# A change to a kernel

A Trainium2 kernel in Tile for eight cores. Each change is traced through the code before it is run; then its result is given, and at the end why.

## The inputs

From the reference program:

~~~python
kernel_name = 'mk_vit_tower_d1_tok_img768_r4_a7be16'
~~~

The reference program's inputs, by name, type and shape, before any split over the cores:

~~~text
x: bfloat16 [64, 3, 224, 224]
L0_tok_ln1_g: bfloat16 [768]
L0_tok_ln1_b: bfloat16 [768]
L0_tok_W: bfloat16 [768, 192]
L0_tok_b: bfloat16 [192]
L0_tok_ln2_g: bfloat16 [192]
L0_tok_ln2_b: bfloat16 [192]
L0_attn_w_qkv: bfloat16 [576, 192]
L0_attn_b_qkv: bfloat16 [576]
L0_attn_w_proj: bfloat16 [192, 192]
L0_attn_b_proj: bfloat16 [192]
L0_ffn_ln1_g: bfloat16 [192]
L0_ffn_ln1_b: bfloat16 [192]
L0_ffn_in_w: bfloat16 [576, 192]
L0_ffn_in_b: bfloat16 [576]
L0_ffn_out_w: bfloat16 [192, 192]
L0_ffn_out_b: bfloat16 [192]
L0_ffn_mlp_w1: bfloat16 [192, 768]
L0_ffn_mlp_b1: bfloat16 [768]
L0_ffn_mlp_w2: bfloat16 [768, 192]
L0_ffn_mlp_b2: bfloat16 [192]
L0_ffn_ln2_g: bfloat16 [192]
L0_ffn_ln2_b: bfloat16 [192]
L0_ffn_gate_w: bfloat16 [4, 192]
L0_ffn_gate_b: bfloat16 [4]
L0_ffn_exp_w1: bfloat16 [4, 192, 768]
L0_ffn_exp_b1: bfloat16 [4, 768]
L0_ffn_exp_w2: bfloat16 [4, 768, 192]
L0_ffn_exp_b2: bfloat16 [4, 192]
~~~

## The kernel

This version passes the check below.

~~~python
from itertools import chain
from concourse import mybir
from concourse.masks import make_identity
F32 = mybir.dt.float32
BF = mybir.dt.bfloat16
ALU = mybir.AluOpType
ACTF = mybir.ActivationFunctionType
NG = 2
NT = 7
P = 112
D = 192
GC = NT * P
EPS = 1e-5
LO, HI = 1e-30, 1e30
CHUNKS = ((0, 4), (4, 3))
def input_shard_spec():
    return {"x": (("core_a", "core_b", "hbm"), None, None, None)}
class Kern:
    def __init__(self, tc, ins, outs):
        self.tc, self.nc, self.ins, self.out = tc, tc.nc, ins, outs[0]
    def tile(self, shape, dt, name):
        return self.const.tile(shape, dt, name=name)
    def padded(self, shape, name, ones=False, eng=None):
        t = self.tile(shape, BF, name)
        flat = t[96:128].rearrange("p a b c -> p (a b c)" if len(shape) == 4 else "p a b -> p (a b)" if len(shape) == 3 else "p a b c d -> p (a b c d)")
        (eng or self.nc.vector).memset(flat.bitcast(F32), 0.0)
        if ones:
            flat = t[96:97, 1].rearrange("p a b -> p (a b)") if len(shape) == 4 else t[96:97, 1]
            (eng or self.nc.vector).memset(flat.bitcast(mybir.dt.uint32), 0x3F803F80)
        return t
    def mm(self, shape, dt, name):
        return self.pmm.tile(shape, dt, name=name, tag="mm")
    def load_x(self, g, X):
        for b in range(4):
            for wh in range(2):
                for c in range(3):
                    src = self.ins["x"][4 * g + b, c, :, wh * P:wh * P + P].rearrange("(h q) w -> h q w", q=16)
                    lo = 56 * wh + 14 * b
                    turn = (self.nc.sync, self.nc.gpsimd, self.nc.sync, self.nc.gpsimd, self.nc.sync, self.nc.scalar)
                    eng = (self.nc.gpsimd if c == 1 else self.nc.sync) if g else self.nc.gpsimd if b and 3 * wh + c == 4 else turn[3 * wh + c]
                    eng.dma_start(out=X[lo:lo + 14, g, c], in_=src)
    def row_bcast(self, name, n=P):
        t = self.tile([n, D], BF, name=f"bc_{name}")
        self.nc.gpsimd.dma_start(out=t[:], in_=self.ins[name][None, :].to_broadcast([n, D]))
        return t
    def setup_a(self):
        nc, ins = self.nc, self.ins
        self.wtg = self.hp.tile([128, 2, 6, D], BF, name="wtg", tag="hT")
        wt = self.wtg[:, 0]
        nc.scalar.dma_start(out=wt.rearrange("r (ph c) e -> r ph c e", ph=2),
                            in_=ins["L0_tok_W"][:, :].rearrange("(ph r c) e -> r ph c e", ph=2, c=3))
        self.g1 = self.tile([128, 6], BF, "g1")
        self.b1 = self.tile([128, 6], BF, "b1")
        for t, n in ((self.g1, "L0_tok_ln1_g"), (self.b1, "L0_tok_ln1_b")):
            nc.scalar.dma_start(out=t[:].rearrange("r (ph c) -> r ph c", ph=2),
                                in_=ins[n][:].rearrange("(ph r c) -> r ph c", ph=2, c=3))
        self.ident = self.tile([128, 128], BF, "ident")
        make_identity(nc, self.ident[:])
        self.ones = self.tile([128, 128], BF, "ones")
        nc.vector.memset(self.ones[:], 1.0)
        self.mhalf = self.tile([P, NT], F32, "mhalf")
        nc.vector.memset(self.mhalf[:], -0.5)
        self.eps = self.tile([P, 1], F32, "eps")
        nc.vector.memset(self.eps[:], EPS)
        junk = self.tile([P, 1], F32, "junk")
        nc.scalar.activation(out=junk[:], in_=self.eps[:], func=ACTF.Sqrt)
    def setup(self):
        nc, ins = self.nc, self.ins
        wt, wg, g1, b1 = self.wtg[:, 0], self.wtg[:, 1], self.g1, self.b1
        nc.vector.tensor_tensor(out=wg, in0=wt, in1=g1[:].unsqueeze(2).to_broadcast([128, 6, D]), op=ALU.mult)
        b1bc = self.work.tile([128, 6, P], BF, name="b1bc", tag="xk")
        nc.vector.tensor_copy(out=b1bc[:], in_=b1[:].unsqueeze(2).to_broadcast([128, 6, P]))
        ps = self.mm([128, 2, D], F32, "ps_c")
        for i in range(6):
            nc.tensor.matmul(ps[:, 0, :], lhsT=self.ones[:], rhs=wg[:, i, :], start=i == 0, stop=i == 5)
        for i in range(6):
            nc.tensor.matmul(ps[:P, 1, :], lhsT=b1bc[:, i, :], rhs=wt[:, i, :], start=i == 0, stop=i == 5)
        cs = self.tmp.tile([128, D], F32, name="cs")
        nc.scalar.mul(cs[:], ps[:, 0, :], 1.0 / 768)
        self.wc = self.tile([128, 6, D + 1], BF, "wc")
        nc.vector.tensor_tensor(out=self.wc[:, :, 0:D], in0=wg, in1=cs[:].unsqueeze(1).to_broadcast([128, 6, D]), op=ALU.subtract)
        nc.vector.memset(self.wc[:, :, D:D + 1], 1.0)
        self.cbc = self.tile([P, D], F32, "cbc")
        nc.vector.tensor_copy(out=self.cbc[:], in_=ps[:P, 1, :])
        hot = self.mm([128, 512], F32, "hot")
        rhs = self.wtg[:].rearrange("p a b c -> p (a b c)")
        for i in range(14):
            nc.tensor.matmul(hot[:], lhsT=self.ones[:], rhs=rhs[:, 0:512], start=True, stop=True)
        self.turn = 0
        self.wqk = [self.padded([128, 2, 2, 12, 16], f"wqk{l}") for l in range(2)]
        self.wv = [self.padded([128, 2, 12, 16], f"wv{l}") for l in range(2)]
        self.wpt = [self.padded([128, 2, D], f"wpt{l}") for l in range(2)]
        self.xTs = [self.padded([128, 2, GC], f"xT{i}", True, None if i < 2 else nc.gpsimd) for i in range(3)]
        self.ks = [self.padded([128, 2, GC], f"k{i}", eng=nc.gpsimd if i == 0 else None) for i in range(2)]
        for i, t in enumerate(self.ks):
            (nc.vector if i else nc.gpsimd).memset(t[96:97].rearrange("p a b -> p (a b)").bitcast(mybir.dt.uint32), 0x3F803F80)
        self.recs = self.tile([128, 2 * NG * 4, 2, 12], F32, "recs")
        self.qm = [self.xp.tile([128, 2, 6, GC], BF, name="qm0", tag="X")]
        self.zt = self.tile([128, 294], BF, "zt")
        nc.gpsimd.memset(self.zt[:96].bitcast(F32), 0.0)
        nc.gpsimd.memset(self.zt[96:128].bitcast(mybir.dt.uint32), 0xC300C300)
    def pads(self):
        nc = self.nc
        self.aTs = [self.padded([128, 2, NT * 2, 56], f"aT{i}", True, nc.gpsimd) for i in range(2)]
        self.gw = self.padded([128, 2, 4], "gw", eng=nc.gpsimd)
        self.w1 = self.padded([128, 2, 5, 768], "w1", eng=nc.gpsimd)
        self.tri = self.tile([P, NT, 4, 4], F32, "tri")
        nc.gpsimd.memset(self.tri[:], 0.0)
        for e in range(1, 4):
            self.last = nc.gpsimd.memset(self.tri[:, :, e, 0:e], 1.0).ins
    def clear_queries(self, qm):
        for m in range(2):
            self.nc.sync.dma_start(out=qm[:, m].rearrange("p b c -> p (b c)").rearrange("p (r f) -> p r f", f=294),
                                   in_=self.zt[:].unsqueeze(1).to_broadcast([128, 16, 294]))
    def load_attn(self, l):
        nc, ins = self.nc, self.ins
        wq, wp = (("L0_attn_w_qkv", "L0_attn_w_proj"), ("L0_ffn_in_w", "L0_ffn_out_w"))[l - 1]
        stage = self.pp.tile([97, 2112], BF, name=f"stage{l}", tag="pt")
        nat = stage[:96, 0:1152].rearrange("r (a k) -> r a k", a=6)
        natp = stage[:96, 1152:1536].rearrange("r (a k) -> r a k", a=2)
        bt = stage[96:97, 1536:2112]
        nc.sync.dma_start(out=nat, in_=ins[wq][:, :].rearrange("(a r) k -> r a k", r=96))
        nc.sync.dma_start(out=natp, in_=ins[wp][:, :].rearrange("(a r) k -> r a k", r=96))
        return nat, natp, bt
    def load_bias(self, l, loaded):
        nc, ins = self.nc, self.ins
        bq, bp = (("L0_attn_b_qkv", "L0_attn_b_proj"), ("L0_ffn_in_b", "L0_ffn_out_b"))[l - 1]
        eng = nc.gpsimd if l == 1 else nc.sync
        eng.dma_start(out=loaded[2], in_=ins[bq][None, :])
        eng.dma_start(out=self.wpt[l - 1][96:97, 1, :], in_=ins[bp][None, :])
    def setup_attn(self, l, loaded):
        nc = self.nc
        nat, natp, bt = loaded
        copy, small = (nc.scalar.copy, nc.gpsimd) if l == 1 else (nc.vector.tensor_copy, nc.vector)
        wqk, wv, wpt = self.wqk[l - 1], self.wv[l - 1], self.wpt[l - 1]
        order = "k (d h) -> k h d" if l == 1 else "k (h d) -> k h d"
        for kk in range(2):
            ps = self.mm([96, 576], BF, "ps_w")
            for a in range(6):
                nc.tensor.transpose(ps[:, a * 96:(a + 1) * 96], nat[:, a, kk * 96:(kk + 1) * 96], self.ident[:96, :96])
            for s in range(3):
                src = ps[:, s * D:(s + 1) * D].rearrange(order, h=12)
                dst = wv[:96, kk] if s == 2 else wqk[:96, kk, s]
                copy(out=dst, in_=src)
            yield
        for s in range(3):
            src = bt[:, s * D:(s + 1) * D].rearrange(order, h=12)
            dst = wv[96:97, 1] if s == 2 else wqk[96:97, 1, s]
            small.tensor_copy(out=dst, in_=src)
        ps = self.mm([96, 2, D], BF, "ps_wp")
        for kk in range(2):
            for o in range(2):
                nc.tensor.transpose(ps[:, kk, o * 96:(o + 1) * 96], natp[:, o, kk * 96:(kk + 1) * 96], self.ident[:96, :96])
        copy(out=wpt[:96], in_=ps[:])
        yield
    def load_ffn(self):
        nc, ins = self.nc, self.ins
        w1 = self.w1
        w2 = self.tile([128, 5, 6, D], BF, "w2")
        for kk in range(2):
            nc.sync.dma_start(out=w1[:96, kk, 4, :], in_=ins["L0_ffn_mlp_w1"][kk * 96:(kk + 1) * 96, :])
            nc.sync.dma_start(out=w1[:96, kk, 0:4, :], in_=ins["L0_ffn_exp_w1"][:, kk * 96:(kk + 1) * 96, :].rearrange("e k h -> k e h"))
        nc.sync.dma_start(out=w1[96:97, 1, 4, :], in_=ins["L0_ffn_mlp_b1"][None, :])
        nc.sync.dma_start(out=w1[96:97, 1, 0:4, :], in_=ins["L0_ffn_exp_b1"][:, :][None, :, :])
        nc.sync.dma_start(out=w2[:, 4], in_=ins["L0_ffn_mlp_w2"][:, :].rearrange("(m r) e -> r m e", r=128))
        for e in range(4):
            nc.sync.dma_start(out=w2[:, e], in_=ins["L0_ffn_exp_w2"][e].rearrange("(m r) e -> r m e", r=128))
        self.w2 = w2
        self.gn = self.tile([4, D], BF, "gn")
        nc.sync.dma_start(out=self.gn[:], in_=ins["L0_ffn_gate_w"][:, :])
        nc.sync.dma_start(out=self.gw[96:97, 1, :], in_=ins["L0_ffn_gate_b"][None, :])
        self.eb2 = self.tile([4, D], BF, "eb2")
        nc.sync.dma_start(out=self.eb2[:], in_=ins["L0_ffn_exp_b2"][:, :])
        self.mb2 = self.row_bcast("L0_ffn_mlp_b2")
        self.aff = {}
        for k in (1, 2):
            g = self.tile([96, 2, 2], BF, f"aff{k}")
            nc.sync.dma_start(out=g[:, 0, :], in_=ins[f"L0_ffn_ln{k}_g"][:].rearrange("(a r) -> r a", r=96))
            nc.sync.dma_start(out=g[:, 1, :], in_=ins[f"L0_ffn_ln{k}_b"][:].rearrange("(a r) -> r a", r=96))
            self.aff[k] = g
    def setup_ffn(self):
        nc = self.nc
        ps = self.mm([96, 2, 4], BF, "ps_g")
        for kk in range(2):
            nc.tensor.transpose(ps[:, kk, :], self.gn[:, kk * 96:(kk + 1) * 96], self.ident[:4, :4])
        nc.vector.tensor_copy(out=self.gw[:96], in_=ps[:])
        for k, g in tuple(self.aff.items()):
            self.aff[k] = self.tile([96, 2, 2], F32, f"afff{k}")
            nc.vector.tensor_copy(out=self.aff[k][:], in_=g[:])
    def rsqrt(self, out, var, eps, act=False):
        nc = self.nc
        if act:
            nc.scalar.activation(out=out, in_=var, func=ACTF.Sqrt, bias=self.eps[:])
            nc.vector.reciprocal(out=out, in_=out)
            return
        nc.vector.tensor_scalar(out=out, in0=var, scalar1=eps, scalar2=None, op0=ALU.add)
        nc.gpsimd.tensor_tensor(out=out, in0=out, in1=self.mhalf[:, 0:out.shape[-1]], op=ALU.pow)
    def stats(self, src, t0, n, want_var=False, act=False):
        nc = self.nc
        st = self.work.tile([P, 4, 6], F32, name="st", tag="st")
        mv = self.work.tile([P, 4, 2], F32, name="mv", tag="mv", bufs=4)
        for i in range(n):
            nc.vector.bn_stats(out=st[:, i, :], in_=src[:, t0 + i, :])
            nc.vector.bn_aggr(out=mv[:, i, :], in_=st[:, i, :])
        rs = self.work.tile([P, 4], F32, name="rstd", tag="rstd", bufs=4)
        self.rsqrt(rs[:, 0:n], mv[:, 0:n, 1], EPS, act)
        return (mv[:, :, 0], rs) if not want_var else (mv[:, :, 0], rs, mv[:, :, 1])
    def apply(self, dst, d0, src, t0, n, mean, rstd, act=False):
        nc = self.nc
        if act:
            off = self.work.tile([P, 4], F32, name="off", tag="off")
            nc.vector.scalar_tensor_tensor(out=off[:, 0:n], in0=mean[:, 0:n], scalar=-1.0, in1=rstd[:, 0:n], op0=ALU.mult, op1=ALU.mult)
        for i in range(n):
            if act and i % 2:
                nc.scalar.activation(out=dst[:, d0 + i, :], in_=src[:, t0 + i, :], func=ACTF.Identity, scale=rstd[:, i:i + 1], bias=off[:, i:i + 1])
            else:
                nc.vector.tensor_scalar(out=dst[:, d0 + i, :], in0=src[:, t0 + i, :], scalar1=mean[:, i:i + 1],
                                        scalar2=rstd[:, i:i + 1], op0=ALU.subtract, op1=ALU.mult)
    def new_xT(self):
        self.turn += 1
        return self.xTs[self.turn % 3]
    def flip(self, xT, src, s0, t0, n, aff=None, img=False, wide=False):
        nc = self.nc
        for kk in range(2):
            ps = self.psS.tile([96, 4 * P], BF, name="psT", tag="S") if wide else self.mm([96, 4 * P], BF, "psT")
            for i in range(n):
                nc.tensor.transpose(ps[:, i * P:(i + 1) * P], src[:, s0 + i, kk * 96:(kk + 1) * 96], self.ident[:P, :P])
            dst, sp = xT[:96, kk, t0 * P:(t0 + n) * P], ps[:, 0:n * P]
            if img:
                dst = xT[:96, kk, :].rearrange("k (b u h) -> k u b h", b=4, h=14)[:, 2 * t0:2 * (t0 + n)]
                sp = sp.rearrange("k (u b h) -> k u b h", b=4, h=14)
            if aff is None:
                nc.vector.tensor_copy(out=dst, in_=sp)
            else:
                nc.vector.tensor_scalar(out=dst, in0=sp, scalar1=aff[:, 0, kk:kk + 1], scalar2=aff[:, 1, kk:kk + 1],
                                        op0=ALU.mult, op1=ALU.add)
    def pixels(self, g, X, t, s_):
        nc = self.nc
        a = g == 0
        if t == 0:
            s_["ssq"] = self.tile([P, NT], F32, f"ssq{g}")
            s_["y"] = self.big.tile([P, NT, D + 1], F32, name=f"yr{g}", tag="b1")
            s_["Y"] = []
        xs = self.work.tile([P, 768], BF, name="xs", tag="xs", bufs=3)
        (nc.vector if a else nc.gpsimd).tensor_copy(out=xs[:].rearrange("p (a w) -> p a w", w=16),
                                                    in_=X[:, g, :, :, t * 16:(t + 1) * 16].rearrange("p c q w -> p (c q) w"))
        yield
        sq = self.work.tile([P, 768], BF, name="sq", tag="sq", bufs=1)
        nc.scalar.activation(out=sq[:], in_=xs[:], func=ACTF.Square, accum_out=s_["ssq"][:, t:t + 1])
        ps = self.ppo.tile([128, 6, P], BF, name="psX", tag="po")
        for ph in range(2):
            for c in range(3):
                nc.tensor.transpose(ps[:, ph * 3 + c, :], xs[:, c * 256 + ph * 128:c * 256 + (ph + 1) * 128], self.ident[:P, :P])
        yield
        xk = self.work.tile([128, 6, P], BF, name="xk", tag="xk")
        copy = nc.vector.tensor_copy if a or t > 2 else nc.scalar.copy
        copy(out=xk[:], in_=ps[:])
        if a:
            if t in (0, 4):
                s_["Y"].append(self.psS.tile([128, 2, 512], F32, name="Y", tag="S"))
            py = self.quarters(s_["Y"][-1])[:, t % 4, 0:D + 1]
        else:
            py = self.mm([P, D + 1], F32, "py")[:]
        for i in range(6):
            nc.tensor.matmul(py, lhsT=xk[:, i, :], rhs=self.wc[:, i, :], start=i == 0, stop=i == 5)
        yield
        if not a:
            copy(out=s_["y"][:, t, :], in_=py)
        yield
    def pipeline(self, units):
        for i in range(len(units) + 2):
            for d, n in ((0, 1), (1, 1), (2, 1)):
                if 0 <= i - d < len(units):
                    next(units[i - d], None)
            yield
    def quarters(self, Y):
        return Y[:P].rearrange("p a (b f) -> p (a b) f", b=2)
    def variance1(self, s_, yp, t0, n):
        nc = self.nc
        m = self.work.tile([P, NT], F32, name="m", tag="m")
        rs = self.work.tile([P, NT], F32, name="rs", tag="rs")
        nc.vector.tensor_scalar(out=m[:, 0:n], in0=yp[:, 0:n, D], scalar1=1.0 / 768, scalar2=None, op0=ALU.mult)
        nc.vector.tensor_tensor(out=m[:, 0:n], in0=m[:, 0:n], in1=m[:, 0:n], op=ALU.mult)
        nc.vector.scalar_tensor_tensor(out=rs[:, 0:n], in0=s_["ssq"][:, t0:t0 + n], scalar=1.0 / 768, in1=m[:, 0:n], op0=ALU.mult, op1=ALU.subtract)
        return rs
    def scaled(self, s_, yp, rs, t0, n):
        for t in range(t0, t0 + n):
            self.nc.vector.scalar_tensor_tensor(out=s_["y"][:, t, 0:D], in0=yp[:, t - t0, 0:D], scalar=rs[:, t - t0:t - t0 + 1],
                                                in1=self.cbc[:], op0=ALU.mult, op1=ALU.add)
    def gains(self, eng, z, h0, t0, n):
        bc = lambda v: v[:].unsqueeze(1).to_broadcast([P, n, D])
        eng.tensor_tensor(out=z[:, 0:n, :], in0=z[:, 0:n, :], in1=bc(self.g2), op=ALU.mult)
        eng.tensor_tensor(out=h0[:, t0:t0 + n, :], in0=z[:, 0:n, :], in1=bc(self.b2), op=ALU.add)
    def chain_b(self, s_, t0, n, xn, xT):
        h0, y = s_["h0"], s_["y"][:, :, 0:D]
        yp = s_["y"][:, t0:t0 + n]
        rs = self.variance1(s_, yp, t0, n)
        self.rsqrt(rs[:, 0:n], rs[:, 0:n], EPS)
        yield
        self.scaled(s_, yp, rs, t0, n)
        z = self.work.tile([P, 4, D], BF, name="z", tag="z")
        mean, r2 = self.stats(y, t0, n)
        yield
        self.apply(z, 0, y, t0, n, mean, r2)
        self.gains(self.nc.vector, z, h0, t0, n)
        mean, r3 = self.stats(h0, t0, n)
        yield
        self.apply(xn, t0, h0, t0, n, mean, r3)
        yield
        self.flip(xT, xn, t0, t0, n, img=True)
        yield
    def moments(self, src, t0, n):
        nc = self.nc
        st = self.work.tile([P, 4, 6], F32, name="st", tag="st")
        mv = self.work.tile([P, 4, 2], F32, name="mv", tag="mv", bufs=4)
        for i in range(n + 1):
            if i < n:
                nc.vector.bn_stats(out=st[:, i, :], in_=src[:, t0 + i, :])
            if i:
                nc.vector.bn_aggr(out=mv[:, i - 1, :], in_=st[:, i - 1, :])
        rs = self.work.tile([P, 4], F32, name="rstd", tag="rstd", bufs=4)
        nc.scalar.activation(out=rs[:, 0:n], in_=mv[:, 0:n, 1], func=ACTF.Sqrt, bias=self.eps[:])
        return mv, rs
    def chain_a(self, s_, t0, n, xn, xT):
        nc = self.nc
        h0, y = s_["h0"], s_["y"][:, :, 0:D]
        yp = self.quarters(s_["Y"][t0 // 4])
        rs = self.variance1(s_, yp, t0, n)
        nc.scalar.activation(out=rs[:, 0:n], in_=rs[:, 0:n], func=ACTF.Sqrt, bias=self.eps[:])
        yield
        nc.vector.reciprocal(out=rs[:, 0:n], in_=rs[:, 0:n])
        self.scaled(s_, yp, rs, t0, n)
        mv, r2 = self.moments(y, t0, n)
        yield
        nc.vector.reciprocal(out=r2[:, 0:n], in_=r2[:, 0:n])
        z = self.work.tile([P, 4, D], BF, name="z", tag="z")
        self.apply(z, 0, y, t0, n, mv[:, :, 0], r2, True)
        yield
        self.gains(nc.vector, z, h0, t0, n)
        mv, r3 = self.moments(h0, t0, n)
        yield
        nc.vector.reciprocal(out=r3[:, 0:n], in_=r3[:, 0:n])
        self.apply(xn, t0, h0, t0, n, mv[:, :, 0], r3, True)
        s_["rs"] = r3
        yield
        self.flip(xT, xn, t0, t0, n, img=True, wide=True)
        yield
    def qkv(self, l, g, xT, W, s_):
        nc = self.nc
        wqk, wv, wpt = W
        q = self.qkp.tile([96, 2, GC], BF, name=f"q{l}{g}", tag="q")
        k = self.ks[g]
        qm = self.qm[g]
        early = l == 1 and g == 0
        both = l == 1
        v = s_["v"] = self.qkp.tile([P, 4, 2, 12, 17], BF, name=f"v{l}{g}", tag="v")
        nc.gpsimd.memset(v[:, :, :, :, 16:17], 1.0)
        s_.update(k=k, qm=qm, wpt=wpt)
        def bank(odd, shape, name):
            return self.psS.tile(shape, F32, name=name, tag="S") if early and odd else self.mm(shape, F32, name)
        def evac(odd):
            return nc.scalar.copy if both and odd else nc.vector.tensor_copy
        for m in range(2):
            for s in range(2):
                if m and s:
                    early = both = False
                both = both and (early or m == 0)
                for ip in range(2):
                    ps = bank(ip, [96, 392], "psqk")
                    cols = slice(ip * 392, ip * 392 + 392)
                    for kk in range(2):
                        nc.tensor.matmul(ps[:], lhsT=wqk[:, kk, s].rearrange("k h d -> k (h d)")[:, m * 96:(m + 1) * 96],
                                         rhs=xT[:, kk, cols], start=kk == 0, stop=kk == 1)
                    evac(ip)(out=(k if s else q)[:96, m, cols], in_=ps[:])
                    if s or not ip:
                        yield
                if s == 0:
                    for i in range(6):
                        (nc.gpsimd if (i % 2 if early else i > 3) and m == 0 else nc.sync).dma_start(out=qm[16 * i:16 * i + 16, m, i, :], in_=q[16 * i:16 * i + 16, m])
                    yield "half" if m else None
            for b in range(2 * m, 2 * m + 2):
                ps = bank(b % 2, [P, 2, D], "psv")
                for ch in range(2):
                    for kk in range(2):
                        lhs = xT[:, kk, b * 196 + 84 * ch:b * 196 + 84 * ch + P]
                        nc.tensor.matmul(ps[:, ch, :], lhsT=lhs, rhs=wv[:, kk].rearrange("k h d -> k (h d)"), start=kk == 0, stop=kk == 1)
                self.mark = evac(b % 2)(out=v[:, b, :, :, 0:16], in_=ps[:].rearrange("p c (h d) -> p c h d", d=16)).ins
                yield
    def row_max(self, k, qm, b):
        nc = self.nc
        nm = self.work.tile([128, 2, 12], F32, name="nm", tag="nm", bufs=1)
        for m in range(2):
            for qc in range(2):
                for i3 in range(2):
                    S = self.psS.tile([128, 2, 512], F32, name="Sm", tag="S")
                    for j in range(3):
                        i = 3 * i3 + j
                        nc.tensor.matmul(S[:, j // 2, (j % 2) * 196:(j % 2) * 196 + 196], lhsT=qm[:96, m, i, b * 196 + 68 * qc:b * 196 + 68 * qc + 128],
                                         rhs=k[:96, m, b * 196:(b + 1) * 196], start=True, stop=True, skip_group_check=True)
                    for j in range(3):
                        nc.vector.reduce_max(out=nm[:, qc, 6 * m + 3 * i3 + j:6 * m + 3 * i3 + j + 1],
                                             in_=S[:, j // 2, (j % 2) * 196:(j % 2) * 196 + 196], axis=mybir.AxisListType.X)
        nb = self.work.tile([128, 2, 12], BF, name="nb", tag="nb", bufs=1)
        nc.vector.tensor_scalar(out=nb[:], in0=nm[:], scalar1=-1.0, scalar2=None, op0=ALU.mult)
        nt = self.work.tile([12, 196], BF, name="nt", tag="nt", bufs=1)
        for qc in range(2):
            ps = self.mm([12, 128], BF, "pnm")
            nc.tensor.transpose(ps[:], nb[:, qc, :], self.ident[:])
            nc.vector.tensor_copy(out=nt[:, 68 * qc:68 * qc + 128], in_=ps[:])
        for m in range(2):
            nc.sync.dma_start(out=qm[96:97, m, :, b * 196:(b + 1) * 196], in_=nt[6 * m:6 * m + 6, :])
    def core(self, l, g, s_, safe=False):
        nc = self.nc
        k, qm, v = s_["k"], s_["qm"], s_["v"]
        aT = self.aTs[g]
        pos, ats = {}, {}
        def scores(b, m, pr):
            S = self.psS.tile([128, 2, 512], F32, name="S", tag="S")
            for ch in range(2):
                nc.tensor.matmul(S[:P, ch, 0:392], lhsT=k[:, m, b * 196 + 84 * ch:b * 196 + 84 * ch + P],
                                 rhs=qm[:, m, 2 * pr:2 * pr + 2, b * 196:(b + 1) * 196], start=True, stop=True)
            pt = self.pp.tile([P, 2, 392], BF, name="pt", tag="pt")
            nc.scalar.activation(out=pt[:], in_=S[:P, :, 0:392], func=ACTF.Exp, scale=0.25)
            return pt
        def values(b, m, pr, pt):
            if m == 0 and pr == 0:
                pos[b] = self.ppo.tile([128, 2, 12, 17], F32, name="po", tag="po")
            for i in range(2):
                h = 6 * m + 2 * pr + i
                for qc in range(2):
                    for ch in range(2):
                        kn = 84 if ch == 0 else P
                        c0 = i * 196 + 68 * qc
                        nc.tensor.matmul(pos[b][:, qc, h, :], lhsT=pt[:kn, ch, c0:c0 + 128], rhs=v[:kn, b, ch, h, :],
                                         start=ch == 0, stop=ch == 1, skip_group_check=True)
        def normed(b):
            rec = self.recs[:, (2 * l - 2 + g) * 4 + b].unsqueeze(3)
            nc.vector.reciprocal(out=rec, in_=pos[b][:, :, :, 16:17])
            ats[b] = self.work.tile([128, 2, 12, 16], BF, name="at", tag="at")
            nc.vector.tensor_tensor(out=ats[b][:], in0=pos[b][:, :, :, 0:16], in1=rec.to_broadcast([128, 2, 12, 16]), op=ALU.mult)
        def turned(b):
            pt = self.mm([96, 2, 2, 128], BF, "pat")
            for kk in range(2):
                for qc in range(2):
                    nc.tensor.transpose(pt[:, kk, qc, :], ats[b][:, qc].rearrange("p h d -> p (h d)")[:, kk * 96:(kk + 1) * 96], self.ident[:])
            for qc, (u0, u1, c0) in enumerate(((0, 9, 0), (9, 14, 58))):
                nc.vector.tensor_copy(out=aT[:96, :, u0:u1, b * 14:(b + 1) * 14],
                                      in_=pt[:, :, qc, c0:c0 + 14 * (u1 - u0)].rearrange("k a (u h) -> k a u h", h=14))
        pairs = [(b, m, pr) for b, m in ((0, 0), (1, 0), (0, 1), (1, 1), (2, 0), (2, 1), (3, 0), (3, 1)) for pr in range(3)]
        pts, done = {}, []
        for i in range(27):
            if i < 24:
                b, m, pr = pairs[i]
                if safe and m == 0 and pr == 0:
                    self.row_max(k, qm, b)
                pts[i] = scores(*pairs[i])
            if done:
                turned(done.pop())
            if 1 < i < 26:
                b, m, pr = pairs[i - 2]
                values(b, m, pr, pts.pop(i - 2))
                if m == 1 and pr == 2:
                    normed(b)
                    done.append(b)
            yield
    def safe_sums(self):
        nc = self.nc
        flat = self.recs[:].rearrange("p a q h -> p (a q h)")
        ok = self.work.tile([128, 8 * NG * 24], BF, name="ok", tag="xs", bufs=3)
        okp = self.work.tile([128, 1], BF, name="okp", tag="okp", bufs=1)
        nc.vector.tensor_scalar(out=ok[:], in0=flat, scalar1=LO, scalar2=None, op0=ALU.is_gt)
        nc.vector.scalar_tensor_tensor(out=ok[:], in0=flat, scalar=HI, in1=ok[:], op0=ALU.is_lt, op1=ALU.mult)
        nc.vector.tensor_reduce(out=okp[:], in_=ok[:], axis=mybir.AxisListType.X, op=ALU.min)
        ok = self.work.tile([128, 8], BF, name="oks", tag="oks", bufs=1)
        nc.vector.tensor_copy(out=ok[:], in_=okp[:].to_broadcast([128, 8]))
        every = self.work.tile([128, 8, 8], BF, name="every_ok", tag="eok", bufs=1)
        with self.tc.collective(replica_groups=[list(range(8))], shared_outs=[every[:]], sems=1) as cc:
            (recv,) = cc.sems
            cc.remote_dma_broadcast_einops(every[:], ok[:], remote_sem=recv, repeat="R p f -> S p R f")
            cc.wait_inc(recv, 16, acquire=[every[:]])
        return every
    def count(self, every):
        nc = self.nc
        both = self.work.tile([128, 1], F32, name="both", tag="both", bufs=1)
        nc.vector.reduce_sum(out=both[:], in_=every[:, :, 0], axis=mybir.AxisListType.X)
        sums = self.work.tile([128, 1], BF, name="sums", tag="sums", bufs=1)
        nc.vector.tensor_copy(out=sums[:], in_=both[:])
        ps = self.mm([1, 1], F32, "psf")
        nc.tensor.matmul(ps[:], lhsT=sums[:], rhs=self.ones[:, 0:1], start=True, stop=True)
        n = self.work.tile([1, 1], mybir.dt.int32, name="fine", tag="fine", bufs=1)
        nc.vector.tensor_copy(out=n[:], in_=ps[:])
        return n
    def add_proj(self, g, s_, res, out):
        nc = self.nc
        aT, wpt = self.aTs[g], s_["wpt"]
        for t0 in range(0, NT, 2):
            n = min(2, NT - t0)
            ps = self.mm([P, 2, D], F32, "psp")
            for i in range(n):
                t = t0 + i
                for kk in range(2):
                    nc.tensor.matmul(ps[:, i, :], lhsT=aT[:, kk, 2 * t:2 * t + 2, :].rearrange("k u p -> k (u p)"), rhs=wpt[:, kk, :], start=kk == 0, stop=kk == 1)
            nc.vector.tensor_tensor(out=out[:, t0:t0 + n, :], in0=ps[:, 0:n, :], in1=res[:, t0:t0 + n, :], op=ALU.add)
            yield
    def expert(self, e, xT, t0, n, hT=None):
        nc = self.nc
        if hT is None:
            hT = self.hp.tile([128, 6, 4 * P], BF, name="hT", tag="hT")
        N = n * P
        for mp in range(3):
            S = self.psS.tile([128, 2, 512], F32, name="S", tag="S")
            for i in range(2):
                m = 2 * mp + i
                for kk in range(2):
                    nc.tensor.matmul(S[:, i, 0:N], lhsT=self.w1[:, kk, e, m * 128:(m + 1) * 128],
                                     rhs=xT[:, kk, t0 * P:t0 * P + N], start=kk == 0, stop=kk == 1)
            nc.scalar.activation(out=hT[:, 2 * mp:2 * mp + 2, 0:N], in_=S[:, :, 0:N], func=ACTF.Gelu)
        return hT
    def w2mm(self, e, hT, ps, i):
        for m in range(6):
            self.nc.tensor.matmul(ps, lhsT=hT[:, m, i * P:(i + 1) * P], rhs=self.w2[:, e, m, :], start=m == 0, stop=m == 5)
    def ffn_in(self, g, s_):
        nc = self.nc
        x1 = s_["x1"]
        if "xT" not in s_:
            s_["xT"], s_["x1b"] = self.xTs[2 - g], self.big.tile([P, NT, D], F32, name=f"x1b{g}", tag="b1")
        xT, x1b = s_["xT"], s_["x1b"]
        for t0, n in CHUNKS:
            self.flip(xT, x1, t0, t0, n)
            yield
        nc.gpsimd.tensor_tensor(out=x1b[:], in0=x1[:], in1=self.mb2[:].unsqueeze(1).to_broadcast([P, NT, D]), op=ALU.add)
        yield
    def mlp(self, g, s_):
        nc = self.nc
        xT, x2, h1 = s_["xT"], s_["x1b"], s_["h1"]
        xTe = s_["xTe"] = self.xTs[2 * g]
        xm = self.work.tile([P, NT, D], BF, name=f"xm{g}", tag="xn")
        hs, ms = [], []
        s_["hs"] = hs
        for t0, n in CHUNKS:
            hs.append(self.expert(4, xT, t0, n))
            yield
        for hT, (t0, n) in zip(hs, CHUNKS):
            for i in range(n):
                ps = self.mm([P, D], F32, "psm")
                self.w2mm(4, hT, ps[:], i)
                nc.vector.tensor_tensor(out=x2[:, t0 + i, :], in0=ps[:], in1=x2[:, t0 + i, :], op=ALU.add)
            ms.append(self.stats(x2, t0, n))
            yield
        for (mean, rs), (t0, n) in zip(ms, CHUNKS):
            self.apply(xm, t0, x2, t0, n, mean, rs)
            self.flip(xTe, xm, t0, t0, n, self.aff[2])
            yield
        nc.gpsimd.tensor_tensor(out=x2[:], in0=x2[:], in1=h1[:], op=ALU.add)
    def gate(self, g, s_):
        nc = self.nc
        xT, base, h1 = s_["xTe"], s_["x1b"], s_["h1"]
        pg = self.mm([P, NT, 4], F32, "pg")
        for t in range(NT):
            for kk in range(2):
                nc.tensor.matmul(pg[:, t, :], lhsT=xT[:, kk, t * P:(t + 1) * P], rhs=self.gw[:, kk, :], start=kk == 0, stop=kk == 1)
        W = lambda n, s: self.work.tile(s, F32, name=f"{n}{g}", tag=n)
        yield
        lg = W("lg", [P, NT, 4])
        nc.vector.tensor_copy(out=lg[:], in_=pg[:])
        sh = [P, NT, 4, 4]
        le, lo = lg[:].unsqueeze(3).to_broadcast(sh), lg[:].unsqueeze(2).to_broadcast(sh)
        c1, c2 = W("c1", sh), W("c2", sh)
        nc.vector.tensor_tensor(out=c1[:], in0=lo, in1=le, op=ALU.is_gt)
        nc.vector.tensor_tensor(out=c2[:], in0=lo, in1=le, op=ALU.is_equal)
        nc.vector.tensor_tensor(out=c2[:], in0=c2[:], in1=self.tri[:], op=ALU.mult)
        nc.vector.tensor_tensor(out=c1[:], in0=c1[:], in1=c2[:], op=ALU.add)
        sel, tmp, ss = W("sel", [P, NT, 4]), W("tmp", [P, NT, 4]), W("ss", [P, NT, 1])
        nc.vector.reduce_sum(out=sel[:].unsqueeze(3), in_=c1[:], axis=mybir.AxisListType.X)
        nc.vector.tensor_scalar(out=sel[:], in0=sel[:], scalar1=1.5, scalar2=None, op0=ALU.is_lt)
        nc.vector.tensor_tensor(out=tmp[:], in0=sel[:], in1=lg[:], op=ALU.mult)
        nc.vector.reduce_sum(out=ss[:], in_=tmp[:], axis=mybir.AxisListType.X)
        nc.vector.scalar_tensor_tensor(out=tmp[:], in0=ss[:].to_broadcast([P, NT, 4]), scalar=-0.5, in1=lg[:], op0=ALU.mult, op1=ALU.add)
        yield
        nc.scalar.activation(out=tmp[:], in_=tmp[:], func=ACTF.Tanh)
        nc.vector.tensor_scalar(out=tmp[:], in0=tmp[:], scalar1=0.5, scalar2=0.5, op0=ALU.mult, op1=ALU.add)
        gt = W("gt", [P, NT, 4])
        nc.vector.tensor_tensor(out=gt[:], in0=tmp[:], in1=sel[:], op=ALU.mult)
        gb = self.work.tile([P, NT, 4], BF, name=f"gb{g}", tag="gb")
        nc.vector.tensor_copy(out=gb[:], in_=gt[:])
        pgt = self.mm([4, GC], BF, "pgt")
        for t in range(NT):
            nc.tensor.transpose(pgt[:, t * P:(t + 1) * P], gb[:, t, :], self.ident[:P, :P])
        yield
        gT = self.work.tile([4, GC], BF, name=f"gT{g}", tag="gT")
        nc.vector.tensor_copy(out=gT[:], in_=pgt[:])
        for t0 in range(0, NT, 2):
            n = min(2, NT - t0)
            ps = self.mm([P, 2, D], F32, "psb")
            for i in range(n):
                nc.tensor.matmul(ps[:, i, :], lhsT=gT[:, (t0 + i) * P:(t0 + i + 1) * P], rhs=self.eb2[:], start=True, stop=True)
            nc.vector.tensor_tensor(out=base[:, t0:t0 + n, :], in0=ps[:, 0:n, :], in1=base[:, t0:t0 + n, :], op=ALU.add)
        s_["gt"] = gt
    def experts(self, g, s_, piecewise=False):
        nc = self.nc
        xT, base, res = s_["xTe"], s_["x1b"], s_["x"]
        def second(e, hT, t0, n, only=None):
            gt = s_["gt"]
            for i in range(n) if only is None else (only,):
                ps = self.mm([P, D], F32, "pse")
                self.w2mm(e, hT, ps[:], i)
                t = t0 + i
                nc.vector.scalar_tensor_tensor(out=(res if e == 3 else base)[:, t, :], in0=ps[:], scalar=gt[:, t, e:e + 1],
                                               in1=base[:, t, :], op0=ALU.mult, op1=ALU.add)
        last = None
        for t0, n in CHUNKS:
            for e in range(4):
                hT = self.expert(e, xT, t0, n)
                if piecewise and t0 and e == 3:
                    for i in range(n):
                        second(*last, i)
                        second(e, hT, t0, n, i)
                        yield
                    return
                if last:
                    second(*last)
                last = (e, hT, t0, n)
                yield
        second(*last)
    def share(self, g, res, t0=0, n=NT, last=False, pieces=None):
        nc, tc = self.nc, self.tc
        if t0 == 0:
            self.every = self.xp.tile([P, 8 * NT * D], BF, name=f"every{g}", tag="X")
        every = self.every[:, 8 * t0 * D:8 * (t0 + n) * D].rearrange("p (r f) -> p r f", r=8)
        with tc.collective(replica_groups=[list(range(8))], shared_outs=[every], sems=1) as cc:
            (recv,) = cc.sems
            if pieces is None:
                cc.remote_dma_broadcast_einops(every, res[:, t0:t0 + n].rearrange("p t e -> p (t e)"), remote_sem=recv, repeat="R p f -> S p R f")
            for t in pieces or ():
                i = t - t0
                cc.remote_dma_broadcast_einops(every[:, :, i * D:(i + 1) * D], res[:, t], remote_sem=recv, repeat="R p f -> S p R f")
            cc.wait_inc(recv, 16 * len(pieces or (0,)), acquire=[every])
        step = 4
        for r in range(0, 8, step):
            for wh in range(2):
                out = self.out[:].rearrange("(r g b) (h w t) e -> w g (b h) r (t e)", g=NG, b=4, w=2, t=NT)[wh, g]
                out = out[:, r:r + step, t0 * D:(t0 + n) * D]
                eng = nc.scalar if last and wh else nc.sync
                eng.dma_start(out=out, in_=every[56 * wh:56 * wh + 56, r:r + step])
    def run(self):
        nc, tc = self.nc, self.tc
        with (tc.sbuf_pool(name="const", bufs=1) as self.const, tc.sbuf_pool(name="xp", bufs=2) as self.xp,
              tc.sbuf_pool(name="work", bufs=2) as self.work, tc.sbuf_pool(name="tmp", bufs=1) as self.tmp, tc.sbuf_pool(name="big", bufs=2) as self.big, tc.sbuf_pool(name="xt", bufs=2) as self.xt,
              tc.sbuf_pool(name="qkp", bufs=2) as self.qkp, tc.sbuf_pool(name="pp", bufs=4) as self.pp,
              tc.sbuf_pool(name="hp", bufs=3) as self.hp,
              tc.psum_pool(name="psS", bufs=2) as self.psS, tc.psum_pool(name="pmm", bufs=2) as self.pmm,
              tc.psum_pool(name="ppo", bufs=2) as self.ppo):
            X = self.xp.tile([P, NG, 3, 16, P], BF, name="X", tag="X")
            self.setup_a()
            self.load_x(0, X)
            self.setup()
            self.tb = self.row_bcast("L0_tok_b")
            self.g2 = self.row_bcast("L0_tok_ln2_g")
            self.b2 = self.row_bcast("L0_tok_ln2_b")
            nc.vector.tensor_tensor(out=self.cbc[:], in0=self.cbc[:], in1=self.tb[:], op=ALU.add)
            loaded = self.load_attn(1)
            self.load_x(1, X)
            self.load_bias(1, loaded)
            self.clear_queries(self.qm[0])
            st = [dict(h0=self.tile([P, NT, D], BF, f"h0_{g}"), h1=self.tile([P, NT, D], BF, f"h1_{g}")) for g in range(NG)]
            A, B = st
            def first(g):
                xn = self.work.tile([P, NT, D], BF, name=f"xa{g}", tag="xn")
                xT = self.new_xT()
                c = [self.chain_b(st[g], *CHUNKS[i], xn, xT) for i in range(2)]
                for k, i in enumerate((0, 0, 1, 0, 1, 0, 1, 0, 1, 1)):
                    next(c[i])
                    yield
                    if k == 5:
                        qm = self.xp.tile([128, 2, 6, GC], BF, name="qm1", tag="X")
                        self.clear_queries(qm)
                        self.qm.append(qm)
                yield from self.qkv(1, g, xT, W1, st[g])
            def second(g):
                yield from self.add_proj(g, st[g], st[g]["h0"], st[g]["h1"])
                yield from self.prep2(g, st[g], W2)
            def third(g):
                yield from self.add_proj(g, st[g], st[g]["x"], st[g]["x1"])
                yield from self.ffn_in(g, st[g])
            def go(gen, n=1):
                for _ in range(n):
                    next(gen, None)
            W1, W2 = ((self.wqk[l], self.wv[l], self.wpt[l]) for l in range(2))
            def late():
                with tc.issue_after(self.last):
                    loaded = self.load_attn(2)
                    self.load_bias(2, loaded)
                    self.load_ffn()
                yield
                with tc.issue_after(self.mark):
                    self.weave(self.setup_attn(2, loaded), None)
                    self.setup_ffn()
                yield
            f1 = first(1)
            with tc.manual_schedule(engines={mybir.EngineType.PE, mybir.EngineType.Activation, mybir.EngineType.DVE, mybir.EngineType.Pool}):
                pa = [self.pixels(0, X, t, A) for t in range(NT)]
                pb = [self.pixels(1, X, t, B) for t in range(NT)]
                xn = self.work.tile([P, NT, D], BF, name="xa0", tag="xn")
                xT = self.new_xT()
                go(pa[0])
                go(pa[1])
                go(pa[0])
                c = []
                for t in range(1, NT):
                    if t + 1 < NT:
                        go(pa[t + 1])
                    go(pa[t])
                    go(pa[t - 1], 2)
                    if t == 5:
                        c.append(self.chain_a(A, *CHUNKS[0], xn, xT))
                        go(c[0])
                go(pa[6], 2)
                c.append(self.chain_a(A, *CHUNKS[1], xn, xT))
                go(c[0])
                go(c[1])
                for p in pb[:2]:
                    go(p)
                self.weave(self.setup_attn(1, loaded), None)
                for p in pb[2:]:
                    go(p)
                self.pads()
                units = self.pipeline(pb)
                q0 = self.qkv(1, 0, xT, W1, A)
                for k in "0u1u0u1u01u0u11qqqqufqquqqfuf":
                    go(dict(zip("01uqf", (*c, units, q0, f1)))[k])
                junk = self.tile([P, 1], F32, "junk2")
                nc.scalar.activation(out=junk[:], in_=A["rs"][:, 0:1], func=ACTF.Exp)
                go(f1)
            if True:
                a1 = self.core(1, 0, A)
                self.weave(self.head(a1, 10), chain(q0, self.head(f1, 6)), 1.0)
                self.weave(a1, chain(self.to_half(f1), late()), 1.3)
            s0, s1 = second(0), second(1)
            if True:
                self.weave(self.core(1, 1, B), chain(f1, self.to_half(s0)), 1.2)
            if True:
                self.weave(self.core(2, 0, A), chain(s0, self.to_half(s1)), 1.2)
            if True:
                self.weave(self.core(2, 1, B), chain(s1, third(0)), 0.9)
            def ffn():
                mA, mB, gA, gB, eA = self.mlp(0, A), self.mlp(1, B), self.gate(0, A), self.gate(1, B), self.experts(0, A)
                go(mA, 2)
                self.weave(third(1), None)
                go(mA, 2)
                go(mB)
                go(mA)
                go(mB)
                go(mA, 2)
                go(gA)
                go(mB)
                go(gA)
                go(mB)
                go(eA)
                go(gA, 2)
                go(mB)
                go(eA)
                go(mB, 2)
                go(gB)
                go(eA)
                go(gB)
                go(eA)
                go(gB)
                go(eA)
                go(gB)
                self.weave(eA, None)
                self.share(0, A["x"])
                eB = self.experts(1, B, True)
                go(eB, 5)
                yield
                self.share(1, B["x"], *CHUNKS[0])
                go(eB, 2)
                self.weave(eB, None)
                self.share(1, B["x"], *CHUNKS[1], last=True, pieces=range(4, NT))
            every_ok = self.safe_sums()
            fast = ffn()
            go(fast)
            n = self.count(every_ok)
            fine = nc.values_load(n[0:1, 0:1], min_val=0, max_val=1024, skip_runtime_bounds_check_because="a count of at most 128 partitions of 8 cores")
            go(fast)
            with tc.If(fine < 1024, preferred_fallthrough_block=False):
                for g in range(NG):
                    self.qm[g] = self.xp.tile([128, 2, 6, GC], BF, name=f"qms{g}", tag="X")
                    self.clear_queries(self.qm[g])
                for l, prep in ((1, lambda g: self.prep1(g, st[g], W1)), (2, second)):
                    for g in range(NG):
                        self.weave(prep(g), None)
                        self.weave(self.core(l, g, st[g], True), None)
                self.weave(third(0), None)
                self.weave(ffn(), None)
    def to_half(self, gen):
        for step in gen:
            yield
            if step == "half":
                return
    def head(self, gen, n):
        for _ in range(n):
            next(gen)
            yield
    def weave(self, main, side, ratio=0.0):
        due = 0.0
        for _ in main:
            due += ratio
            while side is not None and due >= 1.0:
                due -= 1.0
                next(side, None)
        for _ in side or ():
            pass
    def prep1(self, g, s_, W):
        h0 = s_["h0"]
        xn = self.work.tile([P, NT, D], BF, name=f"xa{g}", tag="xn")
        xT = self.new_xT()
        for t0, n in CHUNKS:
            mean, rs = self.stats(h0, t0, n)
            yield
            self.apply(xn, t0, h0, t0, n, mean, rs)
            self.flip(xT, xn, t0, t0, n, img=True)
            yield
        yield from self.qkv(1, g, xT, W, s_)
    def prep2(self, g, s_, W):
        nc = self.nc
        h1 = s_["h1"]
        if "x" not in s_:
            s_["x"] = self.work.tile([P, NT, D], BF, name=f"x{g}", tag="x")
            s_["x1"] = self.work.tile([P, NT, D], BF, name=f"x1{g}", tag="x1")
        x = s_["x"]
        xn = self.work.tile([P, NT, D], BF, name=f"xb{g}", tag="xn")
        xT = self.new_xT()
        mv = s_["mv"] = self.work.tile([P, NT, 2], F32, name=f"mv2{g}", tag="mv2")
        def ready(t0, n):
            st = self.work.tile([P, 4, 6], F32, name="st", tag="st")
            for i in range(n):
                nc.vector.bn_stats(out=st[:, i, :], in_=h1[:, t0 + i, :])
                nc.vector.bn_aggr(out=mv[:, t0 + i, :], in_=st[:, i, :])
            r2 = self.work.tile([P, 4], F32, name=f"r2{g}", tag="r2")
            nc.vector.tensor_scalar(out=r2[:, 0:n], in0=mv[:, t0:t0 + n, 1], scalar1=1.0 + EPS, scalar2=EPS * EPS, op0=ALU.mult, op1=ALU.add)
            nc.gpsimd.tensor_tensor(out=r2[:, 0:n], in0=r2[:, 0:n], in1=self.mhalf[:, 0:n], op=ALU.pow)
            return r2
        r2 = []
        for c in CHUNKS:
            r2.append(ready(*c))
            yield
        for r, (t0, n) in zip(r2, CHUNKS):
            self.apply(xn, t0, h1, t0, n, mv[:, t0:t0 + n, 0], r)
            yield
        for t0, n in CHUNKS:
            self.flip(xT, xn, t0, t0, n, self.aff[1], img=True)
            yield
        yield from self.qkv(2, g, xT, W, s_)
        rs = self.work.tile([P, NT], F32, name=f"rx{g}", tag="rx")
        self.rsqrt(rs[:], mv[:, :, 1], EPS)
        for t in range(NT):
            nc.gpsimd.tensor_scalar(out=x[:, t, :], in0=h1[:, t, :], scalar1=mv[:, t, 0:1], scalar2=rs[:, t:t + 1], op0=ALU.subtract, op1=ALU.mult)
        yield
def kernel(tc, ins, outs):
    Kern(tc, ins, outs).run()
~~~

## The check

Each version is built for the chip and then run in the instruction-level simulator with its race detector on. The run must end, and the outputs must be finite and agree with the reference within bounds. A version can fail by a data race, a semaphore race, a deadlock, NaN or inf, wrong values, a read of memory that it has not written, or a refusal by the build. The simulator fills memory that was never written with NaN and refuses most reads of bytes that still belong to an earlier tile. Tile gives a tile its slot at its first write; tiles of one tag take their slots in the order in which the code first writes them, while other ready work may be reordered; a deadlock over slots is found when the kernel is built. The race detector takes semaphore waits and drains, with what follows from them, as order. Queue order serves between TensorE's matmuls and transposes, except in the row-tile case below; on another engine it does not order a compute instruction's write after an earlier compute instruction's read, whatever the distance. It also counts as data races, when nothing orders them, two engines on one PSUM bank and 32-partition quadrant, reads included; two matmuls from different row tiles of one tiling mode into one bank and quadrant; and two Pool instructions in which different Q7 cores both read or both write the same 16 partitions, the cores being counted from each operand's start partition. A wait on an engine's compute instruction covers its earlier compute instructions. Most reads of SBUF or PSUM bytes last written under another tensor's name are refused, padding included.

## Change 1, to the kernel above

~~~diff
--- before.py
+++ after.py
@@ -726,7 +726,7 @@
                 self.pads()
                 units = self.pipeline(pb)
                 q0 = self.qkv(1, 0, xT, W1, A)
-                for k in "0u1u0u1u01u0u11qqqqufqquqqfuf":
+                for k in "0u1u010u10u11uqqqqufqquqqfuf":
                     go(dict(zip("01uqf", (*c, units, q0, f1)))[k])
                 junk = self.tile([P, 1], F32, "junk2")
                 nc.scalar.activation(out=junk[:], in_=A["rs"][:, 0:1], func=ACTF.Exp)
~~~

### Trace

1. The diff has one hunk: the schedule string becomes "0u1u010u10u11uqqqqufqquqqfuf". It changes the order, and possibly the number, of steps of `c[0]`, `c[1]`, `units`, `q0` and `f1`. It touches PSUM tags "po", "mm" and "S", the work tags of the chains, and the tile `yr1` (tag "b1", shape [112, 7, 193]).

2. Counts for the chains. The old string has 0 four times and 1 five times; the new string has 0 at indices 0, 4, 6, 9 (four) and 1 at 2, 5, 8, 11, 12 (five). `c[0]` had two `go` calls before the string and `c[1]` had one, so both reach the sixth yield of `chain_a`. Both flips into `xT` come before the first q. This part closes.

3. Counts for q and f. Both strings hold eight q and three f, and the extra `go(f1)` follows. These are unchanged.

4. Count for u. In the old string u stands at indices 1, 3, 5, 7, 10, 12, 19, 23, 27, which is nine. In the new string it stands at 1, 3, 7, 10, 13, 18, 22, 26, which is eight. The string also shrinks from 29 to 28 characters.

5. Does the pipeline need nine? `for i in range(len(units) + 2)` with seven units gives i = 0..8, each ending in a yield. At each i the calls are `next(units[i - d], None)` for d = 0, 1, 2. Every `pb` unit already had its first step (the `xs` copy). So d=0 does Square and transposes, d=1 does the `xk` copy and `py` matmuls, and d=2 does `copy(out=s_["y"][:, t, :], in_=py)`.
   First trip i=0: unit 0 transposes. Middle trip i=4: unit 4 transposes, unit 3 makes `py`, unit 2 is copied to `y`. Trip i=7: unit 6 makes `py`, unit 5 is copied. Trip i=8: only unit 6 is copied.
   With eight u the trip i=8 never runs in the string.

6. Does later code finish `units`? `units` is local to `run` and is named only in the string's dictionary. The later `weave` calls take `a1`, `q0`, `f1`, `late()` and others. No line advances `pb[6]` again, so `yr1[:, 6, :]` gets no pixel copy.

7. Who else writes `yr1[:, 6]`? `scaled` writes columns 0:D, but only after `variance1`, from the same row as input, and never column D. No memset covers it.

8. When is it read? In `first(1)` the order is c[0], c[0], c[1], ... The first f, after six u (copies 0..3), serves chunk (0, 4), whose rows are ready. The second f serves the same chunk. The third f, after eight u (copies 0..5), starts chunk (4, 3): `tensor_scalar(out=m[:, 0:n], in0=yp[:, 0:n, D] ...)` with t0=4, n=3 reads rows 4, 5, 6 at column 192. Row 6 has no writer.

9. What lies in those bytes? Tag "b1" has two slots; `yr0` takes one and `yr1` the other, both as first users, and `x1b` tiles come later. So the bytes are fresh and hold the NaN fill rather than an old tile's data. A NaN would spread through `rs`, `scaled`, `h0` and on into the whole group B, but the unwritten read comes first.

10. Could the new order stop earlier? "S": both `Y` tiles are read out by step 2 of each chain, and `c[1]` reaches step 2 at index 2, before the wide flip of `c[0]` at index 9. "mm": one `py` stays open across the `qqqq` run, py3 now and py4 before, so the number of open tiles is the same. The last `py`, unit 6, simply has no reader, and its slot is released after its matmuls. "rstd" and "mv" have four buffers for the four statistics of the two chains. No cycle appears.

11. Is a race introduced? The moves shift tracked Tile accesses only; the waits still follow from tile accesses. No manual semaphore is touched.

12. Weighing: the missing ninth pipeline step is certain on every schedule. Its first effect is a VectorE read of `yr1[:, 6, 192]`, which nothing has written. The forecast is a read of never-written memory; the same fault could instead be named as NaN, because the simulator fills such bytes with NaN.

Verdict before the run: it reads memory that it has not written, or goes out of bounds (chance of passing: 3 in 100).

### Result

The version read memory that it had not written, or went out of bounds.

~~~text
concourse.bass_interp.WorkerFailure: Worker process crashed during simulation: 1 (exit code 1), 2 (exit code 1), 3 (exit code 1), 4 (exit code 1), 5 (exit code 1), 6 (exit code 1), 7 (exit code 1), 8 (exit code 1)
Worker 1 raised RuntimeError: Attempt to read data for sbuf tensor yr1_456 (id: 73) accessed memory that's partially uninitialized
(The other workers' errors are in this exception's `raised`, and on stderr.)
~~~

## Trying a fix

Steps 4, 5 and 8 found it: the partially uninitialized SBUF tensor `yr1_456` (id 73), reported by worker 1, is `yr1`, whose row 6 lacks the ninth `u`. A repair must supply that step before the third `f`; the chain section is where the change dropped it.

~~~diff
--- before.py
+++ after.py
@@ -727,5 +727,5 @@
                 units = self.pipeline(pb)
                 q0 = self.qkv(1, 0, xT, W1, A)
-                for k in "0u1u010u10u11uqqqqufqquqqfuf":
+                for k in "0u1u010u1u0u11uqqqqufqquqqfuf":
                     go(dict(zip("01uqf", (*c, units, q0, f1)))[k])
                 junk = self.tile([P, 1], F32, "junk2")
~~~

The string now holds nine `u`, with four `0`, five `1`, eight `q` and three `f`. The ninth `u` precedes the third `f`, so row 6 is written before it is read. From `qqqq` on, the string equals the passing one, with six `u` before it, so the open `mm` and `po` tiles match. Before that, `units` and the chains share no slots. A slot deadlock or second hidden fault is therefore unlikely. Chance of passing: 96 in 100.

The patched version passed the check.

The run confirms that the patched version passes (not run on a chip). The patch cures the fault. It inserts one `u` into the changed string and moves none, so it gives up only the dropped step: six `u` again precede `qqqq`, while their new spacing among the chain steps stays. The code shows other places for the ninth `u`: any before the third `f` writes row 6 ahead of its reader.

## Why change 1 failed

The rule that decides the case comes from the check: every byte that a VectorE instruction reads must have been written, and Tile's tracking of accesses cannot supply a write that the code never issues. Before the change the ninth `u`, ahead of the last `f`, ran trip i = 8 and so protected the read in `variance1`.

On a chip (not run), row 6 would hold leftover bytes. They would enter `rs`, `scaled` and group B's `h0`, which the fallback branch also starts from, so the output would be wrong.

The trace in hindsight. The forecast was right. Step 4 with step 5 decided it, eight advances against nine needed trips, and step 8 found the reader. These hold when recounted: 29 against 28 characters, four `0` and five `1` in both strings, six yields of `chain_a`, copies 0..3 before the first `f` and 0..5 before the third. Step 12's doubt between an unwritten read and NaN is settled by the message, which refuses the read. Step 10's slot question is settled too, since a deadlock over slots is found when the kernel is built and this version reached the simulation. Step 11 is short on evidence about races, and the failing run stopped before it could test all of them; the patched version, which keeps the moved steps, ran through without a report. No second fault showed.

To carry over. When a hand-written schedule string drives a software pipeline, count its advances against units plus drain trips, and check that the trip writing each row precedes the step that reads it.
